# A change to a kernel

A Trainium2 kernel in Tile for eight cores. Each change is traced through the code before it is run; then its result is given, and at the end why.

## The inputs

From the reference program:

~~~python
kernel_name = 'mk_macaron_d1_jaxref_r4_2dcbd9'
~~~

The reference program's inputs, by name, type and shape, before any split over the cores:

~~~text
L0_attn_x: bfloat16 [8, 512, 512]
L0_attn_Wq: bfloat16 [512, 1024]
L0_attn_Wk: bfloat16 [512, 256]
L0_attn_Wv: bfloat16 [512, 128]
L0_attn_Wo: bfloat16 [512, 512]
L0_attn_lq1: bfloat16 [16, 32]
L0_attn_lq2: bfloat16 [16, 32]
L0_attn_lk1: bfloat16 [16, 32]
L0_attn_lk2: bfloat16 [16, 32]
L0_attn_rms_w: bfloat16 [32]
L0_ffn_router_w: bfloat16 [512, 16]
L0_ffn_router_b: bfloat16 [16]
L0_ffn_expert_w: bfloat16 [512, 512]
L0_ffn_expert_b: bfloat16 [512]
~~~

## The kernel

This version passes the check below. Parts that the changes do not touch are left out, as marked.

~~~python
import contextlib
import numpy as np
import ml_dtypes
import concourse.tile as tile
import concourse.bass as bass
from concourse import mybir
from concourse.libnrt import PhysicalAddress, get_dma_mask_from_physical, logical_to_physical_core_id
F32 = mybir.dt.float32
F16 = mybir.dt.float16
BF16 = mybir.dt.bfloat16
I32 = mybir.dt.int32
ALU = mybir.AluOpType
ACTF = mybir.ActivationFunctionType
# ... lines 14 to 16 left out
LAM_INIT = 0.8 - 0.6 * float(np.exp(-0.3 * 0))
NEG = -1e30
# ... lines 19 to 21 left out
def _consts():
    p = np.arange(128)
    ident = np.eye(128, dtype=np.float32)
    sel32 = (p[:, None] % 32 == p[None, :] % 32).astype(np.float32)
    m32 = np.where(np.arange(32)[None, :] > (p[:, None] % 32), NEG, 0.0).astype(np.float32)
    ones = np.ones((128, 128), np.float32)
# ... lines 28 to 34 stand in the diff
    for t in range(4):
        for q in range(128):
            ang = np.float32(128 * t + q) * np.broadcast_to(theta, (2, 2, 16))
            rope[q, t, 0] = np.cos(ang).reshape(-1)
            rope[q, t, 1] = (np.sin(ang) * sign).reshape(-1)
    rope = rope.reshape(128, 512).astype(np.float16)
    e_ = p // 64
    part = (p // 16) % 4
    thr = p % 16
    k16 = np.arange(16)
    selr = np.zeros((128, 256), np.float32)
    for r2 in range(2):
        for k in range(16):
            R, e = k // 2, k % 2
            selr[k, r2 * 128:(r2 + 1) * 128] = ((e_ == e) & (part * 2 + r2 == R))
    blk = (e_[:, None] == e_[None, :]).astype(np.float32)
    oht = (thr[:, None] == k16[None, :]).astype(np.float32)
    ohe = (e_[:, None] == np.arange(2)[None, :]).astype(np.float32)
    pick = np.zeros((128, 128), np.float32)
    pick[0, :] = 1
    pick[64, :] = 1
    lamsel = np.zeros((128, 128), np.float32)
    lamoh = np.zeros((128, 4), np.float32)
# ... lines 58 to 64 left out
    ci = np.zeros((128, 8), np.int32)
# ... lines 66 to 68 left out
def kernel(tc, ins, outs):
# ... lines 70 to 80 left out
    with contextlib.ExitStack() as es:
        P1 = es.enter_context(tc.sbuf_pool(name="persist", bufs=1))
        W = es.enter_context(tc.sbuf_pool(name="work", bufs=2))
        W4 = es.enter_context(tc.sbuf_pool(name="work4", bufs=4))
        PE_ = es.enter_context(tc.psum_pool(name="pse", bufs=4))
        PD = es.enter_context(tc.psum_pool(name="psd", bufs=2))
        PM = es.enter_context(tc.psum_pool(name="psm", bufs=1))
        x_sb = P1.tile([128, 4, 512], BF16, name="x_sb")
        cb = P1.tile([128, cb_np.shape[1]], BF16, name="cb")
        nc.sync.dma_start(out=cb[:, 0:128], in_=cb_d[:, 0:128])
        for t in range(4):
            (nc.scalar if t % 2 else nc.sync).dma_start(out=x_sb[:, t, :], in_=x_in[0][128 * t:128 * t + 128, :])
        rw = P1.tile([128, 4, 16], BF16, name="rw")
        nc.scalar.dma_start(out=rw[:], in_=ins["L0_ffn_router_w"].rearrange("(c p) n -> p c n", p=128))
        rb = P1.tile([1, 16], BF16, name="rb")
        nc.scalar.dma_start(out=rb[:], in_=ins["L0_ffn_router_b"].rearrange("(o n) -> o n", o=1))
        warm = P1.tile([1, 2], F32, name="warm")
        nc.vector.memset(warm[:], 0.0)
        nc.scalar.activation(warm[:, 1:2], warm[:, 0:1], ACTF.Exp)
        nc.sync.dma_start(out=cb[:, 128:256], in_=cb_d[:, 128:256])
        cf = P1.tile([128, cf_np.shape[1]], F32, name="cf")
        nc.sync.dma_start(out=cf[:], in_=cf_d[:])
# ... lines 103 to 109 stand in the diff
        nc.sync.dma_start(out=rope[:], in_=rope_d[:].rearrange("p (t s n) -> p t s n", t=4, s=2))
        We_t = P1.tile([128, 4096], BF16, name="We", tag="We")
        We = We_t[:, 0:2048].rearrange("p (c n) -> p c n", c=4)
        nc.sync.dma_start(out=We, in_=ins["L0_ffn_expert_w"].rearrange("(c p) n -> p c n", p=128))
        be = P1.tile([1, 512], BF16, name="be")
        nc.sync.dma_start(out=be[:], in_=ins["L0_ffn_expert_b"].rearrange("(o n) -> o n", o=1))
        cs = P1.tile([16, 388], F32, name="cs")
        nc.sync.dma_start(out=cs[:], in_=cs_d[:])
        ci = P1.tile([128, 8], I32, name="ci")
        nc.sync.dma_start(out=ci[:], in_=ci_d[:])
        c16 = P1.tile([128, 144], F16, name="c16")
        nc.sync.dma_start(out=c16[:], in_=c16_d[:])
        nc.sync.dma_start(out=cb[:, 256:], in_=cb_d[:, 256:])
        lq = P1.tile([16, 4, 32], BF16, name="lq")
        for i, nm in enumerate(["lq1", "lk1", "lq2", "lk2"]):
            nc.sync.dma_start(out=lq[:, i, :], in_=ins["L0_attn_" + nm][:, :])
        Wo = P1.tile([128, 4, 512], BF16, name="Wo")
        rmsw = P1.tile([128, 1], BF16, name="rmsw")
        for g in range(4):
            nc.sync.dma_start(out=Wo[32 * g:32 * g + 32, :, :],
                              in_=ins["L0_attn_Wo"][128 * g:128 * g + 128, :].rearrange("(h d) n -> d h n", h=4))
            nc.sync.dma_start(out=rmsw[32 * g:32 * g + 32, :], in_=ins["L0_attn_rms_w"].rearrange("(d o) -> d o", o=1))
        ident = cb[:, 0:128]
        ones = cb[:, 128:256]
# ... lines 134 to 140 stand in the diff
        ohe = cf[:, 132:134]
        pick = cf[:, 134:262]
        m32f = cf[:, 262:294]
        selr = cs[:, 0:256]
# ... lines 145 to 147 left out
        state = {}
        def weight_prep():
            csr_ps = PM.tile([128, 16], F32, name="csr_ps", tag="mm")
            for c in range(4):
                nc.tensor.matmul(csr_ps[:], ones, rw[:, c, :], start=(c == 0), stop=(c == 3))
            rb_ps = PM.tile([128, 16], F32, name="rb_ps", tag="mm")
            nc.tensor.matmul(rb_ps[:], ones[0:1, :], rb[:], start=True, stop=True)
            csr = P1.tile([128, 16], F32, name="csr")
            nc.vector.tensor_scalar(out=csr[:], in0=csr_ps[:], scalar1=-1.0, scalar2=None, op0=ALU.mult)
# ... lines 157 to 204 stand in the diff
            mv = P1.tile([128, 4, 2], F32, name="mv" + tag)
            ve = P1.tile([128, 4], F32, name="ve" + tag)
            rstd = P1.tile([128, 4], F32, name="rstd" + tag)
            def f(t, src):
                nc.vector.bn_stats(st[:, t, :], src)
                nc.vector.bn_aggr(mv[:, t, :], st[:, t, :])
                nc.gpsimd.tensor_scalar(out=ve[:, t:t + 1], in0=mv[:, t, 1:2], scalar1=1e-5, scalar2=None, op0=ALU.add)
                nc.gpsimd.tensor_tensor(out=rstd[:, t:t + 1], in0=ve[:, t:t + 1], in1=mhalf[:, 0:1], op=ALU.pow)
            return f, mv, rstd
        def transpose_tile(sb, dst, t, eng):
            tp = PM.tile([128, 4, 128], BF16, name="tp", tag="mm")
            for c in range(4):
                nc.tensor.transpose(tp[:, c, :], sb[:, c * 128:(c + 1) * 128], ident)
            if eng is nc.scalar:
                eng.copy(dst[:, :, t * 128:(t + 1) * 128], tp[:])
            else:
                eng.tensor_copy(dst[:, :, t * 128:(t + 1) * 128], tp[:])
        class FFN:
            def __init__(self, tag):
# ... lines 224 to 253 stand in the diff
                nc.vector.tensor_reduce(out=mx[:], in_=l2[:], axis=AX.X, op=ALU.max, negate=True)
                ex = W.tile([128, 16], F32, name="lexp")
                sm = W.tile([128, 1], F32, name="lsm")
                nc.scalar.activation(ex[:], l2[:], ACTF.Exp, bias=mx[:], scale=1.0, accum_out=sm[:])
                yield
# ... lines 259 to 275 stand in the diff
                    (sem,) = cc.sems
                    inc = cc.remote_dma_broadcast_einops(self.recv[:], self.ST[:], remote_sem=sem, rearrange="R (S e) t -> S (R e) t")
                    cc.wait_inc(sem, inc, acquire=[self.recv[:]])
            def select(self, fill=lambda where: None):
                tag, recv = self.tag, self.recv
                vps = [PE_.tile([128, 512], F32, name="vps%d" % i, tag="en")[:] for i in range(2)]
# ... lines 282 to 285 left out
                nc.scalar.copy(vals_t[:, 512:1024], vps[1])
# ... lines 287 to 292 left out
                for r in range(NR):
                    s = 26 - 4 * r
                    th = ci[:, 0:1] if r == 0 else thr_i[:, r:r + 1]
                    junk = P1.tile([128, 1024], BF16, name="junk")
                    cnt = W.tile([128, 1], F16, name="cnt")
                    nc.vector.tensor_scalar(out=junk[:], in0=vals, scalar1=th.bitcast(F32), scalar2=0.0,
                                            op0=ALU.is_ge, op1=ALU.add, accum_out=cnt[:])
# ... lines 300 to 327 left out
                fill("wait")
# ... lines 329 to 331 left out
                nc.vector.tensor_tensor(out=ge[:], in0=ge[:], in1=self.Sx[:], op=ALU.mult)
                self.w = P1.tile([128, 4], F32, name="w" + tag)
                nc.vector.tensor_reduce(out=self.w[:], in_=ge[:], axis=AX.X, op=ALU.add)
        ET = mybir.EngineType
        manual = contextlib.ExitStack()
        manual.enter_context(tc.manual_schedule(engines={ET.PE, ET.Activation, ET.DVE, ET.Pool}))
        f1 = FFN("f1")
        st, mv, rstd = f1.st, f1.mv, f1.rstd
        xrT = P1.tile([128, 4, 512], BF16, name="xrT", tag="xrT")
        lg = PM.tile([128, 4, 16], F32, name="lg1", tag="at")
# ... lines 342 to 344 left out
        for t in seq:
            nc.vector.bn_stats(st[:, t, :], x_sb[:, t, :])
            nc.vector.bn_aggr(mv[:, t, :], st[:, t, :])
            tp = PE_.tile([128, 4, 128], BF16, name="tpx", tag="en")
            for c in range(4):
                nc.tensor.transpose(tp[:, c, :], x_sb[:, t, c * 128:(c + 1) * 128], ident)
            nc.scalar.copy(xrT[:, :, t * 128:(t + 1) * 128], tp[:])
        weight_prep()
        csr, rbb = state["csr"], state["rbb"]
        for t in seq:
            for c in range(4):
# ... lines 356 to 361 stand in the diff
        def norm(eng, t):
            eng.tensor_scalar(out=xn[:, t, :], in0=x_sb[:, t, :], scalar1=mv[:, t, 0:1], scalar2=rstd[:, t:t + 1], op0=ALU.subtract, op1=ALU.mult)
        l1 = W.tile([128, 4, 16], F32, name="l1a")
        nc.vector.tensor_tensor(out=l1[:], in0=csr[:].unsqueeze(1).broadcast_to([128, 4, 16]), in1=b16(mv[:, :, 0]), op=ALU.mult)
        nc.vector.tensor_tensor(out=l1[:], in0=lg[:], in1=l1[:], op=ALU.add)
        nc.vector.tensor_tensor(out=l1[:], in0=l1[:], in1=b16(rstd[:]), op=ALU.mult)
        nc.vector.tensor_tensor(out=l1[:], in0=l1[:], in1=rbb[:].unsqueeze(1).broadcast_to([128, 4, 16]), op=ALU.add)
        mx = W.tile([128, 4], F32, name="mx4")
# ... lines 370 to 375 stand in the diff
        nc.vector.reciprocal(sm[:], sm[:])
        nc.vector.tensor_tensor(out=f1.Sx[:], in0=f1.Sx[:], in1=b16(sm[:]), op=ALU.mult)
        stp = PM.tile([16, 4, 128], F32, name="stp1", tag="mm")
        for t in range(4):
            nc.tensor.transpose(stp[:, t, :], f1.Sx[:, t, :], identf)
        sv = stp[:].rearrange("e t n -> e (t n)")
        nc.vector.tensor_copy(f1.ST[:, 0:256], sv[:, 0:256])
        nc.scalar.copy(f1.ST[:, 256:512], sv[:, 256:512])
        f1.exchange()
        xnT = P1.tile([128, 4, 512], BF16, name="xnT")
        ycT = P1.tile([128, 4, 512], BF16, name="ycT", tag="xrT")
# ... lines 387 to 392 stand in the diff
            tp = PD.tile([128, 4, 128], BF16, name="tpf", tag="dT")
            for c in range(4):
                nc.tensor.transpose(tp[:, c, :], src[:, c * 128:(c + 1) * 128], ident)
            nc.scalar.copy(dst[:, :, t * 128:(t + 1) * 128], tp[:])
        for t in range(1, 4):
# ... lines 398 to 403 stand in the diff
            T = ycT if part else xnT
            if ci == 0:
# ... lines 406 to 414 stand in the diff
                               ps[:].rearrange("p (m i w) -> p m w i", i=16, w=2))
            else:
# ... lines 417 to 422 stand in the diff
            return ap[:, 0:16, :].rearrange("p (g h) (a e) -> p a g h e", g=4, a=2)[:, a]
        def k4(ap):
            return ap[:, 16:20, :].rearrange("p g (a e) -> p g a e", a=2)
        def rope1(part, t):
            T1 = W.tile([128, 20, 64], F16, name="T1", bufs=3)
            T2 = W.tile([128, 20, 64], F16, name="T2", bufs=3)
            Ts[part, t] = T1, T2
            nc.vector.tensor_tensor(out=T1[:], in0=Rs[part, t][:], in1=rope[:, t, 0, :].unsqueeze(1).broadcast_to([128, 20, 64]), op=ALU.mult)
        def rope2(part, t):
            R = Rs.pop((part, t))
            T1, T2 = Ts.pop((part, t))
            sin = rope[:, t, 1, :].rearrange("p (a w i) -> p a w i", a=2, w=2)
            for w in range(2):
                nc.vector.tensor_tensor(out=half(T2[:], w), in0=half(R[:], 1 - w), in1=sin[:, :, w, :].unsqueeze(1).broadcast_to([128, 20, 2, 16]), op=ALU.mult)
            eng = nc.vector if (part, t) == (1, 3) else nc.gpsimd
            for a in range(2):
                eng.tensor_tensor(out=AB[:, part, t, 0:1024].rearrange("p (a h g e) -> p a g h e", a=2, h=4, g=4)[:, a], in0=q4(T1[:], a), in1=q4(T2[:], a), op=ALU.add)
            eng.tensor_tensor(out=AB[:, part, t, 1024:1280].rearrange("p (a g e) -> p g a e", a=2, g=4), in0=k4(T1[:]), in1=k4(T2[:]), op=ALU.add)
        def expert1(t):
            u = PD.tile([128, 512], F32, name="u1", tag="dT")
            for c in range(4):
                nc.tensor.matmul(u[:], xnT[:, c, t * 128:(t + 1) * 128], We[:, c, :], start=(c == 0), stop=False)
            nc.tensor.matmul(u[:], ones[0:1, :], be[:], start=False, stop=True)
            nc.scalar.activation(y1[:, t, :], u[:], ACTF.Copy, scale=0.5, accum_out=sy[:, 0, t:t + 1])
            sqj = W.tile([128, 512], BF16, name="sqj")
# ... lines 448 to 454 stand in the diff
            nc.vector.tensor_tensor_reduce(out=cvj[:], in0=xn[:, t, :], in1=ycs[t][:], scale=1.0, scalar=0.0, op0=ALU.mult, op1=ALU.add, accum_out=cov[:, t:t + 1])
        peq, dvq, done = [], [], set()
        def P(name, need, f, *a):
            peq.append((name, need, f, a))
        def V(name, need, f, *a):
            dvq.append((name, need, f, a))
# ... lines 461 to 468 stand in the diff
            P("U%d" % t, None, expert1, t)
# ... lines 470 to 481 stand in the diff
                return False
            dvq.pop(0)
            f(*a)
            done.add(name)
            return True
        def run_p():
            name, need, f, a = peq[0]
            while need and need not in done:
                if not run_v():
                    raise RuntimeError(name)
            peq.pop(0)
            f(*a)
            done.add(name)
        def lagged(k):
# ... lines 496 to 498 left out
            if need and (need not in done or need in recent[-k:]):
                return False
            return run_v()
        recent = []
        def beat(npe, ndv, lag=1):
            for _ in range(npe):
# ... lines 505 to 524 stand in the diff
        nc.gpsimd.tensor_tensor(out=vy[:], in0=my[:], in1=my[:], op=ALU.mult)
        sqm = P1.tile([128, 4], F32, name="sqm")
        nc.gpsimd.tensor_scalar(out=sqm[:], in0=sy[:, 1, :], scalar1=1.0 / 512, scalar2=None, op0=ALU.mult)
        nc.gpsimd.tensor_tensor(out=vy[:], in0=sqm[:], in1=vy[:], op=ALU.subtract)
# ... lines 529 to 531 left out
        nc.vector.tensor_tensor(out=al[:, 0, :], in0=vy[:], in1=f1.w[:], op=ALU.mult)
        nc.vector.tensor_tensor(out=al[:, 0, :], in0=al[:, 0, :], in1=cov[:], op=ALU.add)
        nc.vector.tensor_tensor(out=al[:, 0, :], in0=al[:, 0, :], in1=f1.w[:], op=ALU.mult)
        nc.vector.tensor_tensor(out=al[:, 0, :], in0=al[:, 0, :], in1=vxe[:], op=ALU.add)
        nc.gpsimd.tensor_tensor(out=al[:, 0, :], in0=al[:, 0, :], in1=mhalf[:, 0:4], op=ALU.pow)
        nc.vector.tensor_tensor(out=al[:, 1, :], in0=al[:, 0, :], in1=stdx[:], op=ALU.mult)
        nc.vector.tensor_tensor(out=al[:, 2, :], in0=al[:, 0, :], in1=f1.w[:], op=ALU.mult)
        qT = P1.tile([128, 2, 16, 4, 32], F16, name="qT")
        kz, vt, lam = state["kz"], state["vt"], state["lam"]
# ... lines 541 to 544 left out
        def combine(t):
            ps = PE_.tile([128, 2, 128], F32, name="ck", tag="en")
            for a in range(2):
                for i in range(2):
                    nc.tensor.matmul(ps[:, a, :], AB[:, i, t, 1024 + 128 * a:1152 + 128 * a], dgx[:, t, i, :], start=(i == 0), stop=(i == 1))
            for g in range(4):
                pg = slice(32 * g, 32 * g + 32)
                nc.scalar.copy(kz[pg, g, :, 128 * t:128 * t + 128], ps[pg, :, :])
            for a in range(2):
                ps = PE_.tile([128, 4, 128], F32, name="cq", tag="en")
                for h in range(4):
                    o = 512 * a + 128 * h
                    for i in range(2):
                        nc.tensor.matmul(ps[:, h, :], AB[:, i, t, o:o + 128], dgx[:, t, i, :], start=(i == 0), stop=(i == 1))
                nc.vector.tensor_copy(qT[:, a, 4 * t:4 * t + 4, :, :], ps[:].rearrange("p h (j q) -> p j h q", q=32))
            ps = PE_.tile([128, 128], F32, name="cv", tag="en")
            for i in range(2):
                nc.tensor.matmul(ps[:], dgx[:, t, i, :], AB[:, i, t, 1280:1408], start=(i == 0), stop=(i == 1))
            nc.scalar.copy(vt[:, t, :, 0:32], ps[:].rearrange("p (g d) -> p g d", g=4))
# ... lines 564 to 569 stand in the diff
                yield
                nc.gpsimd.tensor_tensor(out=x1[:, t, :], in0=x1[:, t, :], in1=x_sb[:, t, :], op=ALU.add)
                yield
        x2 = P1.tile([128, 4, 512], F32, name="x2", tag="Wq")
        Z2all = P1.tile([128, 16, 4], F32, name="Z2all")
        Zall = P1.tile([128, 16, 4, 2], F32, name="Zall")
# ... lines 576 to 581 stand in the diff
        order_small = [j for j in order if j < 8]
        def ee_view(j):
            if j >= 8:
                o = ((15 - j) % 4) * 4096
# ... lines 586 to 591 left out
        def s1(j, gs):
# ... lines 593 to 595 left out
            if g0 == 0:
                J[j] = dict(nmx=W4.tile([128, 4, 2], F32, name="nmxf", bufs=8), ee=ee_view(j))
            d = J[j]
# ... lines 599 to 601 left out
            en = []
            for a in range(2):
                e = PE_.tile([128, k, 512 // k], F32, name="en", tag="en")
# ... lines 605 to 631 left out
        def prep_t(j, gs):
# ... lines 633 to 637 left out
            for i, g in enumerate(gs):
                nc.vector.tensor_scalar(out=t_[:, i, 0:npad], in0=d["ee"][:, g, 1, 0:npad], scalar1=d["rz"][:, g, 1:2], scalar2=d["nM"][:, g:g + 1], op0=ALU.mult, op1=ALU.add)
        def s2(j, gs):
            d = J[j]
# ... lines 642 to 644 left out
            dT = PD.tile([128, k, 4 // k, 128], F32, name="dT", tag="dT")
            d["PT%d" % gs[0]] = PT = W4.tile([128, k, 4 // k, 128], BF16, name="PT")
            for i, g in enumerate(gs):
                for ch in range(nch):
                    last = ch == nch - 1
                    cs = slice(128 * ch, 128 * ch + 128)
                    nc.tensor.matmul(dT[:, i, ch, :], ee[:, g, 0, cs], dg[:, g, :], start=True, stop=False)
                    nc.tensor.matmul(dT[:, i, ch, :], t_[:, i, cs], ident, start=False, stop=not last)
                    if last:
                        nc.tensor.matmul(dT[:, i, ch, :], mk[:, j % 4, :], ident, start=False, stop=True)
            nc.scalar.activation(PT[:, :, 0:nch, :], dT[:, :, 0:nch, :], ACTF.Exp)
        def s2b(j, gs):
            d = J[j]
# ... lines 658 to 664 stand in the diff
        def slow1(j, g):
            n = 32 * (j + 1)
            if g == 0:
                J[j] = dict(nmx=W4.tile([128, 4, 2], F32, name="nmx"), Z=W4.tile([128, 4, 2], F32, name="Z"), ee=[])
            d = J[j]
# ... lines 670 to 672 left out
            tiles = [PE_.tile([128, 512], F32, name="en", tag="en")[:, 0:n] for a in range(2)]
            for a in range(2):
                nc.tensor.matmul(tiles[a], qT[:, a, j, :, :].rearrange("p h q -> p (h q)"), kz[:, g, a, 0:n], start=True, stop=False)
                nc.tensor.matmul(tiles[a][:, n - 32:n], ident, m32, start=False, stop=True)
            for a in range(2):
                nc.vector.tensor_reduce(out=d["nmx"][:, g, a:a + 1], in_=tiles[a], axis=AX.X, op=ALU.max, negate=True)
            for a in range(2):
                nc.scalar.activation(ee[:, a, 0:n], tiles[a], ACTF.Exp, bias=d["nmx"][:, g, a:a + 1], scale=1.0, accum_out=d["Z"][:, g, a:a + 1])
            nc.gpsimd.tensor_tensor(out=ee[:, 0, n - 32:n], in0=ee[:, 0, n - 32:n], in1=m32f, op=ALU.add)
            d["ee"].append(ee)
        def slow_small(j):
            d = J[j]
            Z = d["Z"]
            d["rz"] = rz = W4.tile([128, 4, 2], F32, name="rz")
            nc.vector.reciprocal(rz[:], Z[:])
            d["c"] = c_ = W4.tile([128, 4], F32, name="cc_")
            zl = W4.tile([128, 4], F32, name="zl")
# ... lines 690 to 696 stand in the diff
            nch = (n + 127) // 128
            npad = nch * 128
            gi = g % 2
            if gi == 0:
                d["dT"] = PD.tile([128, 2, 4, 128], BF16, name="dT", tag="dT")
                d["PT"] = W.tile([128, 2, 4, 128], BF16, name="PTs", tag="R", bufs=3)
            dT, PT, ee, M, rz = d["dT"], d["PT"], d["ee"][g], d["M"], d["rz"]
            dd = W.tile([128, 512], BF16, name="dd", tag="T1", bufs=3)
            e1c = W.tile([128, 512], BF16, name="e1c", tag="T1", bufs=3)
            (nc.gpsimd if j < 8 else nc.vector).tensor_scalar(out=e1c[:, 0:n], in0=ee[:, 1, 0:n], scalar1=d["c"][:, g:g + 1], scalar2=None, op0=ALU.mult)
            nc.vector.tensor_tensor(out=dd[:, 0:n], in0=ee[:, 0, 0:n], in1=e1c[:, 0:n], op=ALU.subtract)
            nc.vector.tensor_reduce(out=M[:, g:g + 1], in_=dd[:, 0:n], axis=AX.X, op=ALU.max)
            dn = W.tile([128, 512], BF16, name="dn", tag="T2", bufs=3)
            if npad > n:
                nc.gpsimd.memset(dn[:, n:npad], NEG)
            nc.vector.tensor_scalar(out=dn[:, 0:n], in0=dd[:, 0:n], scalar1=M[:, g:g + 1], scalar2=rz[:, g, 0:1], op0=ALU.subtract, op1=ALU.mult)
            for ch in range(nch):
                nc.tensor.transpose(dT[:, gi, ch, :], dn[:, ch * 128:(ch + 1) * 128], ident)
            if gi == 1:
                nc.scalar.activation(PT[:, :, 0:nch, :], dT[:, :, 0:nch, :], ACTF.Exp)
                for k in range(2):
                    gg = g - 1 + k
                    for ch in range(nch):
                        nc.tensor.matmul(d["att"][:, gg, :], PT[:, k, ch, :], vt[:, ch, gg, :], start=(ch == 0), stop=(ch == nch - 1))
        T = {}
        def s3(j):
# ... lines 723 to 729 stand in the diff
                T[t] = [W.tile([128, 4, 4, 32], BF16, name="an"), 0]
            T[t][1] += 1
            done = T[t][1] == 4
            an = T[t][0]
            yield
            sq = W4.tile([128, 4, 32], F32, name="sq")
            nc.gpsimd.tensor_tensor(out=sq[:], in0=av[:, :, 0:32], in1=av[:, :, 0:32], op=ALU.mult)
            z2 = W4.tile([128, 4], F32, name="z2")
            nc.vector.scalar_tensor_tensor(out=z2[:], in0=av[:, :, 32], scalar=1e-8, in1=av[:, :, 32], op0=ALU.mult, op1=ALU.mult)
            yield
            ss = W4.tile([128, 4], F32, name="ss")
            nc.vector.tensor_reduce(out=ss[:], in_=sq[:], axis=AX.X, op=ALU.add)
            nc.vector.scalar_tensor_tensor(out=ss[:], in0=ss[:], scalar=1.0 / 32, in1=z2[:], op0=ALU.mult, op1=ALU.add)
            yield
            nc.gpsimd.tensor_tensor(out=ss[:], in0=ss[:], in1=mhalf[:, 0:4], op=ALU.pow)
            yield
            nc.vector.tensor_tensor(out=an[:, j % 4], in0=av[:, :, 0:32], in1=ss[:].unsqueeze(2).broadcast_to([128, 4, 32]), op=ALU.mult)
            if not done:
                return
            del T[t]
            yield "heavy"
            aT = PM.tile([128, 4, 4, 32], BF16, name="aT", tag="mm")
# ... lines 752 to 771 stand in the diff
                jg = wait_s2.pop(0)
                s2(*jg)
            else:
                jg = None
            if wait_av:
                j, gs = wait_av.pop(0)
                s2b(j, gs)
                if gs[-1] == 3:
                    tails.append(s3(j))
                    next(tails[-1])
# ... lines 782 to 791 left out
            for tl in list(tails):
                if tl in heavy:
                    continue
                r = next(tl, "end")
                if r is not None:
                    tails.remove(tl)
                if r == "heavy":
                    heavy.append(tl)
# ... lines 800 to 811 stand in the diff
            slot(2)
        manual.close()
        ok1 = W.tile([128, 128], F32, name="ok1")
        zf = Zall[:].rearrange("p a b c -> p (a b c)")
# ... lines 816 to 819 left out
        nc.vector.tensor_reduce(out=okc[:, 0:1], in_=ok1[:], axis=AX.X, op=ALU.add)
# ... lines 821 to 825 left out
        nc.vector.tensor_reduce(out=okc[:, 1:2], in_=ok2[:, 0], axis=AX.XY, op=ALU.add)
        okp = PM.tile([1, 2], F32, name="okp", tag="mm")
        nc.tensor.matmul(okp[:], onecol, okc[:], start=True, stop=True)
        oks = W.tile([1, 1], F32, name="oks")
        nc.vector.tensor_reduce(out=oks[:], in_=okp[:], axis=AX.X, op=ALU.add)
        bad = W.tile([1, 1], I32, name="bad")
        nc.vector.tensor_scalar(out=bad[:], in0=oks[:], scalar1=float(128 * 192) - 0.5, scalar2=None, op0=ALU.is_lt)
        badr = nc.values_load(bad[:], min_val=0, max_val=1)
        with tc.If(badr == 1):
            for j in range(17):
# ... lines 836 to 839 left out
                        slow2(j - 1, g)
                if j > 0:
                    for _ in s3(j - 1):
# ... lines 843 to 854 stand in the diff
                rank = arm.logical % 8
                if not rank:
                    cc.wait_entry_barrier(synchronizes=[every[:]])
# ... lines 858 to 869 left out
~~~

## The check

Each version is built for the chip and then run in the instruction-level simulator with its race detector on. The run must end, and the outputs must be finite and agree with the reference within bounds. A version can fail by a data race, a semaphore race, a deadlock, NaN or inf, wrong values, a read of memory that it has not written, or a refusal by the build. The simulator fills memory that was never written with NaN and refuses most reads of bytes that still belong to an earlier tile. Tile gives a tile its slot at its first write; tiles of one tag take their slots in the order in which the code first writes them, while other ready work may be reordered; a deadlock over slots is found when the kernel is built.

## Change 1, to the kernel above

~~~diff
--- before.py
+++ after.py
@@ -28,7 +28,7 @@
     mk = np.zeros((128, 4, 128), np.float32)
     for jj in range(4):
         mk[:, jj, :] = np.where(p[None, :] > 32 * jj + (p[:, None] % 32), NEG, 0.0)
-    cb = np.concatenate([ident, ones, sel32, m32, mk.reshape(128, 512), -ones / 512], axis=1).astype(ml_dtypes.bfloat16)
+    cb = np.concatenate([ident, ones, sel32, m32, mk.reshape(128, 512)], axis=1).astype(ml_dtypes.bfloat16)
     theta = (1.0 / 10000.0 ** (np.arange(0, 64, 2, dtype=np.float32) / 64)).astype(np.float32).reshape(2, 1, 16)
     sign = np.array([-1.0, 1.0], np.float32).reshape(1, 2, 1)
     rope = np.zeros((128, 4, 2, 64), np.float32)
@@ -103,7 +103,8 @@
         Wq = P1.tile([128, 4, 1024], BF16, name="Wq")
         for h in range(2):
             nc.sync.dma_start(out=Wq[:, :, 512 * h:512 * h + 512], in_=ins["L0_attn_Wq"][:, 512 * h:512 * h + 512].rearrange("(c p) n -> p c n", p=128))
-        Wkv = P1.tile([128, 4, 384], BF16, name="Wkv")
+        Wkv = P1.tile([128, 4, 400], BF16, name="Wkv")
+        nc.sync.dma_start(out=Wkv[:, :, 384:400], in_=ins["L0_ffn_router_w"].rearrange("(c p) n -> p c n", p=128))
         nc.sync.dma_start(out=Wkv[:, :, 0:256], in_=ins["L0_attn_Wk"].rearrange("(c p) n -> p c n", p=128))
         nc.sync.dma_start(out=Wkv[:, :, 256:384], in_=ins["L0_attn_Wv"].rearrange("(c p) n -> p c n", p=128))
         rope = P1.tile([128, 4, 2, 64], F16, name="rope")
@@ -134,7 +135,6 @@
         sel32 = cb[:, 256:384]
         m32 = cb[:, 384:416]
         mk = cb[:, 416:928].rearrange("p (j k) -> p j k", j=4)
-        avg = cb[:, 928:1056]
         onecol = cf[:, 294:295]
         mhalf = cf[:, 0:4]
         identf = cf[:, 4:132]
@@ -157,48 +157,37 @@
             rbb = P1.tile([128, 16], F32, name="rbb")
             nc.vector.tensor_copy(rbb[:], rb_ps[:])
             state["csr"], state["rbb"] = csr, rbb
-        def weight_prep2():
-            Wec = P1.tile([128, 4, 512], BF16, name="Wec")
-            for c in range(4):
-                w_ps = PE_.tile([128, 512], F32, name="w_ps", tag="en")
-                for k in range(4):
-                    nc.tensor.matmul(w_ps[:], avg, We[:, k, :], start=(k == 0), stop=False)
-                nc.tensor.matmul(w_ps[:], ident, We[:, c, :], start=False, stop=True)
-                nc.scalar.copy(Wec[:, c, :], w_ps[:])
-            be_ps = PM.tile([128, 512], F32, name="be_ps", tag="mm")
-            nc.tensor.matmul(be_ps[:], ones[0:1, :], be[:], start=True, stop=True)
-            beh = P1.tile([128, 512], F32, name="beh")
-            nc.scalar.mul(beh[:], be_ps[:], 0.5)
-            state["Wec"], state["beh"] = Wec, beh
         def attn_prep():
             vt = P1.tile([128, 4, 4, 33], BF16, name="vt")
             nc.gpsimd.memset(vt[:], 1.0)
             kz = P1.tile([128, 4, 2, 512], F16, name="kz")
             nc.gpsimd.memset(kz[:], 0.0)
             state.update(kz=kz, vt=vt)
-        def lambda_prep():
+        def lambda_steps():
+            rmsws = P1.tile([128, 1], F32, name="rmsws")
+            nc.gpsimd.tensor_scalar(out=rmsws[:], in0=rmsw[:], scalar1=float(1.0 - LAM_INIT), scalar2=None, op0=ALU.mult)
             lp = W.tile([16, 2, 32], F32, name="lp")
             nc.gpsimd.tensor_mul(lp[:, 0, :], lq[:, 0, :], lq[:, 1, :])
             nc.gpsimd.tensor_mul(lp[:, 1, :], lq[:, 2, :], lq[:, 3, :])
+            yield
             ls = W.tile([16, 2], F32, name="ls")
             nc.vector.tensor_reduce(out=ls[:], in_=lp[:], axis=AX.X, op=ALU.add)
             le = W.tile([16, 2], F32, name="le")
             nc.scalar.activation(le[:], ls[:], ACTF.Exp)
+            yield
             lamh = W.tile([16, 1], F32, name="lamh")
             nc.vector.scalar_tensor_tensor(out=lamh[:], in0=le[:, 0:1], scalar=LAM_INIT, in1=le[:, 1:2], op0=ALU.add, op1=ALU.subtract)
             lamr = W.tile([16, 4], F32, name="lamr")
             nc.vector.tensor_scalar(out=lamr[:], in0=lamoh[0:16, :], scalar1=lamh[:], scalar2=None, op0=ALU.mult)
-            lam_ps = PM.tile([128, 4], F32, name="lam_ps", tag="mm")
+            yield
+            lam_ps = PD.tile([128, 4], F32, name="lam_ps", tag="dT")
             nc.tensor.matmul(lam_ps[:], lamsel[0:16, :], lamr[:], start=True, stop=True)
             lam = P1.tile([128, 4], F32, name="lam")
             nc.vector.tensor_copy(lam[:], lam_ps[:])
             lamc = P1.tile([128, 4, 2], F32, name="lamc")
             nc.vector.memset(lamc[:], 1.0)
             nc.vector.tensor_scalar(out=lamc[:, :, 1], in0=lam[:], scalar1=-1.0, scalar2=None, op0=ALU.mult)
-            state["lamc"] = lamc
-            rmsws = P1.tile([128, 1], F32, name="rmsws")
-            nc.gpsimd.tensor_scalar(out=rmsws[:], in0=rmsw[:], scalar1=float(1.0 - LAM_INIT), scalar2=None, op0=ALU.mult)
-            state.update(lam=lam, rmsws=rmsws)
+            state.update(lam=lam, rmsws=rmsws, lamc=lamc)
         def stats(tag):
             st = P1.tile([128, 4, 6], F32, name="st" + tag)
             state["st" + tag] = st
@@ -224,30 +213,12 @@
                 self.tag = tag
                 self.sf, self.mv, self.rstd = stats(tag)
                 self.st = state["st" + tag]
-                if tag == "f2":
-                    self.hl = P1.tile([128, 4, 2, 4, 128], BF16, name="hl" + tag, tag="We")
                 self.Sx = P1.tile([128, 4, 16], F32, name="Sx" + tag)
                 self.ST = P1.tile([16, 512], F32, name="ST" + tag, tag="ST")
-                self.rh = P1.tile([128, 4], F32, name="rh" + tag)
-            def pre(self, *args):
-                for _ in self.pre_steps(*args):
-                    pass
-            def pre_steps(self, t, src, hi, lo, eng):
-                tp = PM.tile([128, 2, 4, 128], BF16, name="tp2", tag="mm")
-                for i, sb in enumerate((hi, lo)):
-                    for c in range(4):
-                        nc.tensor.transpose(tp[:, i, c, :], sb[:, c * 128:(c + 1) * 128], ident)
-                self.sf(t, src)
+            def pre_steps(self, t, l0):
+                l1 = W.tile([128, 16], F32, name="l1")
+                nc.vector.scalar_tensor_tensor(out=l1[:], in0=state["csr"][:], scalar=self.mv[:, t, 0:1], in1=l0, op0=ALU.mult, op1=ALU.add)
                 yield
-                nc.vector.tensor_copy(self.hl[:, t], tp[:])
-                lts = [self.hl[:, t, i, c, :] for i in range(2) for c in range(4)]
-                yield
-                lg = PM.tile([128, 16], F32, name="lg", tag="mm")
-                for i, l in enumerate(lts):
-                    nc.tensor.matmul(lg[:], l, rw[:, i % 4, :], start=(i == 0), stop=(i == len(lts) - 1))
-                yield
-                l1 = W.tile([128, 16], F32, name="l1")
-                nc.vector.scalar_tensor_tensor(out=l1[:], in0=state["csr"][:], scalar=self.mv[:, t, 0:1], in1=lg[:], op0=ALU.mult, op1=ALU.add)
                 l2 = W.tile([128, 16], F32, name="l2")
                 nc.vector.scalar_tensor_tensor(out=l2[:], in0=l1[:], scalar=self.rstd[:, t:t + 1], in1=state["rbb"][:], op0=ALU.mult, op1=ALU.add)
                 mx = W.tile([128, 1], F32, name="lmx")
@@ -259,17 +230,20 @@
                 rs = W.tile([128, 1], F32, name="lrs")
                 nc.vector.reciprocal(rs[:], sm[:])
                 nc.vector.tensor_scalar(out=self.Sx[:, t, :], in0=ex[:], scalar1=rs[:], scalar2=None, op0=ALU.mult)
-                stp = PM.tile([16, 128], F32, name="stp", tag="mm")
-                nc.tensor.transpose(stp[:], self.Sx[:, t, :], identf)
+                stp = atb[0:16, 384:512]
+                nc.tensor.transpose(stp, self.Sx[:, t, :], identf)
                 yield
-                nc.vector.tensor_copy(self.ST[:, t * 128:(t + 1) * 128], stp[:])
+                nc.vector.tensor_copy(self.ST[:, t * 128:(t + 1) * 128], stp)
+            def normed(self, t):
+                nc.gpsimd.tensor_scalar(out=self.xn[:, t, :], in0=self.x[:, t, :], scalar1=self.mv[:, t, 0:1], scalar2=self.rstd[:, t:t + 1], op0=ALU.subtract, op1=ALU.mult)
+            def turned(self, t):
+                tr(self.xn[:, t, :], self.xT, t)
             def expert(self, t):
-                nc.gpsimd.tensor_scalar(out=self.rh[:, t:t + 1], in0=self.rstd[:, t:t + 1], scalar1=0.5, scalar2=None, op0=ALU.mult)
-                u = PM.tile([128, 512], F32, name="u", tag="mm")
+                u = PE_.tile([128, 512], F32, name="u", tag="en")
                 for c in range(4):
-                    nc.tensor.matmul(u[:], self.hl[:, t, 0, c, :], state["Wec"][:, c, :], start=(c == 0), stop=(c == 3))
-                nc.scalar.activation(self.y[:, t, :], u[:], ACTF.Copy, scale=self.rh[:, t:t + 1])
-                nc.gpsimd.tensor_tensor(out=self.y[:, t, :], in0=self.y[:, t, :], in1=state["beh"][:], op=ALU.add)
+                    nc.tensor.matmul(u[:], self.xT[:, c, t * 128:(t + 1) * 128], We[:, c, :], start=(c == 0), stop=False)
+                nc.tensor.matmul(u[:], ones[0:1, :], be[:], start=False, stop=True)
+                nc.scalar.mul(self.y[:, t, :], u[:], 0.5)
             def exchange(self):
                 self.recv = P1.tile([16, 512], F32, name="recv" + self.tag, tag="recv")
                 with tc.collective(replica_groups=RG, shared_outs=[self.recv[:]], sems=1) as cc:
@@ -356,6 +330,11 @@
                 nc.tensor.matmul(lg[:, t, :], xrT[:, c, t * 128:(t + 1) * 128], rw[:, c, :], start=(c == 0), stop=(c == 3))
         nc.vector.tensor_scalar(out=vxe[:], in0=mv[:, :, 1], scalar1=1e-5, scalar2=None, op0=ALU.add)
         nc.gpsimd.tensor_tensor(out=rstd[:], in0=vxe[:], in1=mhalf[:, 0:4], op=ALU.pow)
+        def keep_warm(n):
+            wps = PD.tile([128, 512], F32, name="wps", tag="dT")
+            for i in range(n):
+                nc.tensor.matmul(wps[:], ident, x_sb[:, i % 4, :], start=True, stop=True)
+        keep_warm(7)
         def b16(ap):
             return ap.unsqueeze(2).broadcast_to([128, 4, 16])
         xn = P1.tile([128, 4, 512], BF16, name="xn1", tag="x1a")
@@ -370,6 +349,8 @@
         nc.vector.tensor_reduce(out=mx[:], in_=l1[:], axis=AX.X, op=ALU.max)
         nc.vector.tensor_tensor(out=l1[:], in0=l1[:], in1=b16(mx[:]), op=ALU.subtract)
         nc.scalar.activation(f1.Sx[:], l1[:], ACTF.Exp)
+        lgr = P1.tile([128, 4, 16], F32, name="lgr")
+        nc.scalar.copy(lgr[:], lg[:])
         norm(nc.vector, 0)
         sm = W.tile([128, 4], F32, name="sm4")
         nc.vector.tensor_reduce(out=sm[:], in_=f1.Sx[:], axis=AX.X, op=ALU.add)
@@ -387,6 +368,7 @@
         AB = P1.tile([128, 2, 4, 1408], F16, name="AB", tag="AB")
         y1 = P1.tile([128, 4, 512], F32, name="y1", tag="y")
         cov = P1.tile([128, 4], F32, name="cov")
+        yr = P1.tile([128, 4, 16], F32, name="yr")
         sy = P1.tile([128, 2, 4], F32, name="sy")
         my = P1.tile([128, 4], F32, name="my")
         def tr(src, dst, t):
@@ -398,6 +380,7 @@
             norm(nc.vector, t)
         for t in range(4):
             tr(xn[:, t, :], xnT, t)
+        keep_warm(3)
         attn_prep()
         Rs, Ts, ycs = {}, {}, {}
         def proj(part, t, ci):
@@ -406,9 +389,9 @@
                 Rs[part, t] = W.tile([128, 20, 64], F16, name="R", bufs=3)
             R = Rs[part, t]
             ps = PE_.tile([128, 512], F32, name="pj", tag="en")
-            wn = 384 if ci == 2 else 512
+            wn = 400 if ci == 2 else 512
             for c in range(4):
-                wt = Wkv[:, c, :] if ci == 2 else Wq[:, c, 512 * ci:512 * ci + 512]
+                wt = Wkv[:, c, 0:wn] if ci == 2 else Wq[:, c, 512 * ci:512 * ci + 512]
                 nc.tensor.matmul(ps[:, 0:wn], T[:, c, t * 128:(t + 1) * 128], wt, start=(c == 0), stop=(c == 3))
             if ci < 2:
                 nc.scalar.copy(R[:, 8 * ci:8 * ci + 8, :].rearrange("p h (a w i) -> p (h a) w i", a=2, w=2),
@@ -417,6 +400,8 @@
                 nc.scalar.mul(R[:, 16:20, :].rearrange("p h (a w i) -> p (h a) w i", a=2, w=2),
                               ps[:, 0:256].rearrange("p (m i w) -> p m w i", i=16, w=2), float(1.0 / np.sqrt(D)))
                 nc.scalar.copy(AB[:, part, t, 1280:1408], ps[:, 256:384])
+                if part:
+                    nc.scalar.copy(yr[:, t, :], ps[:, 384:400])
         def half(ap, w):
             return ap.rearrange("p h (a w i) -> p h a w i", a=2, w=2)[:, :, :, w, :]
         def q4(ap, a):
@@ -448,7 +433,7 @@
             nc.scalar.activation(sqj[:], u[:], ACTF.Square, scale=0.5, accum_out=sy[:, 1, t:t + 1])
         def centre(t):
             nc.vector.tensor_scalar(out=my[:, t:t + 1], in0=sy[:, 0, t:t + 1], scalar1=1.0 / 512, scalar2=None, op0=ALU.mult)
-            ycs[t] = W.tile([128, 512], BF16, name="yc")
+            ycs[t] = W.tile([128, 512], BF16, name="yc", bufs=4)
             nc.vector.tensor_scalar(out=ycs[t][:], in0=y1[:, t, :], scalar1=my[:, t:t + 1], scalar2=None, op0=ALU.subtract)
         def covar(t):
             cvj = W.tile([128, 512], BF16, name="cvj")
@@ -461,8 +446,9 @@
         def pA(t):
             for i in range(3):
                 P("A%d%d" % (t, i), None, proj, 0, t, i)
+        def pC(t):
+            P("c%d" % t, "yc%d" % t, lambda: tr(ycs[t][:], ycT, t))
         def pB(t):
-            P("c%d" % t, "yc%d" % t, lambda: tr(ycs[t][:], ycT, t))
             for i in range(3):
                 P("B%d%d" % (t, i), None, proj, 1, t, i)
         def pU(t):
@@ -470,12 +456,18 @@
         def vR(p, t):
             V("R%d%d" % (p, t), "AB"[p] + "%d2" % t, rope1, p, t)
             V("S%d%d" % (p, t), None, rope2, p, t)
+        def vA(t):
+            vR(0, t)
+        def vB(t):
+            vR(1, t)
         def vY(t):
             V("yc%d" % t, "U%d" % t, centre, t)
         def vC(t):
             V("cv%d" % t, "U%d" % t, covar, t)
-        pA(0); pA(1); pU(0); pA(2); pU(1); pA(3); pB(0); pU(2); pB(1); pU(3); pB(2); pB(3)
-        vR(0, 0); vR(0, 1); vY(0); vR(0, 2); vC(0); vY(1); vR(0, 3); vC(1); vR(1, 0); vY(2); vC(2); vR(1, 1); vY(3); vC(3); vR(1, 2); vR(1, 3)
+        for f, a in ((pA, 0), (pA, 1), (pU, 0), (pU, 1), (pU, 2), (pC, 0), (pU, 3), (pC, 1), (pA, 2), (pC, 2), (pB, 0), (pC, 3), (pA, 3), (pB, 1), (pB, 2), (pB, 3)):
+            f(a)
+        for f, a in ((vA, 0), (vA, 1), (vY, 0), (vY, 1), (vY, 2), (vY, 3), (vA, 2), (vC, 0), (vB, 0), (vC, 1), (vA, 3), (vC, 2), (vB, 1), (vC, 3), (vB, 2), (vB, 3)):
+            f(a)
         def run_v():
             name, need, f, a = dvq[0]
             if need and need not in done:
@@ -505,20 +497,23 @@
                 if peq:
                     recent.append(peq[0][0])
                     run_p()
+                    if peq and peq[0][0][0] == "c" and peq[0][1] in done:
+                        run_p()
             for _ in range(ndv):
                 lagged(lag)
         def fill(where):
             if where == "wait":
-                lambda_prep()
                 while peq:
                     beat(1, 1)
                 while dvq:
                     run_v()
-                weight_prep2()
             else:
+                next(lams, None)
                 beat(2, 2, 2)
-        while peq[0][0] != "A20":
+        while peq[0][0] != "U2":
             beat(1, 1)
+        lams = lambda_steps()
+        next(lams)
         f1.select(fill)
         nc.gpsimd.tensor_tensor(out=stdx[:], in0=vxe[:], in1=rstd[:], op=ALU.mult)
         vy = P1.tile([128, 4], F32, name="vy")
@@ -564,6 +559,29 @@
         for t in range(4):
             combine(t)
         x1 = y1
+        nbase = P1.tile([128, 4, 16], F32, name="nbase")
+        WoT = P1.tile([128, 4, 4, 128], BF16, name="WoT", tag="xrT")
+        Wor = P1.tile([128, 4, 16], BF16, name="Wor")
+        def router_side():
+            nb = W.tile([128, 4, 16], F32, name="nb")
+            for t in range(4):
+                nc.vector.scalar_tensor_tensor(out=nb[:, t, :], in0=csr[:], scalar=my[:, t:t + 1], in1=yr[:, t, :], op0=ALU.mult, op1=ALU.subtract)
+            for t in range(4):
+                nc.vector.scalar_tensor_tensor(out=nbase[:, t, :], in0=nb[:, t, :], scalar=f1.w[:, t:t + 1], in1=lgr[:, t, :], op0=ALU.mult, op1=ALU.subtract)
+            yield
+            for h in range(4):
+                tp = PM.tile([128, 4, 128], BF16, name="tpw", tag="mm")
+                for c in range(4):
+                    nc.tensor.transpose(tp[:, c, :], Wo[:, h, 128 * c:128 * c + 128], ident)
+                yield
+                nc.vector.tensor_copy(WoT[:, h], tp[:])
+                yield
+            wps = PM.tile([128, 4, 16], F32, name="wor_ps", tag="mm")
+            for h in range(4):
+                for c in range(4):
+                    nc.tensor.matmul(wps[:, h, :], WoT[:, h, c, :], rw[:, c, :], start=(c == 0), stop=(c == 3))
+            yield
+            nc.vector.tensor_copy(Wor[:], wps[:])
         def residual():
             for t in range(4):
                 nc.gpsimd.tensor_scalar(out=x1[:, t, :], in0=y1[:, t, :], scalar1=f1.w[:, t:t + 1], scalar2=None, op0=ALU.mult)
@@ -576,6 +594,12 @@
         lamc = state["lamc"]
         f2 = FFN("f2")
         J = {}
+        atb = PM.tile([128, 512], F32, name="atb", tag="at")
+        slots = [0]
+        def att_view():
+            slots[0] ^= 1
+            o = 132 * slots[0]
+            return atb[:, o:o + 132].rearrange("p (g d) -> p g d", g=4)
         eeb = P1.tile([128, 16384], BF16, name="eeb", tag="big")
         ees = P1.tile([128, 8192], BF16, name="ees", tag="AB")
         order = [15, 7, 14, 6, 13, 5, 4, 12, 3, 11, 2, 10, 1, 0, 9, 8]
@@ -658,7 +682,7 @@
             nch = (j + 4) // 4
             PT = d["PT%d" % gs[0]]
             if gs[0] == 0:
-                d["att"] = PM.tile([128, 4, 33], F32, name="att_ps", tag="at", bufs=1)
+                d["att"] = att_view()
             for i, g in enumerate(gs):
                 for ch in range(nch):
                     nc.tensor.matmul(d["att"][:, g, :], PT[:, i, ch, :], vt[:, ch, g, :], start=(ch == 0), stop=(ch == nch - 1))
@@ -690,7 +714,7 @@
             nc.gpsimd.tensor_tensor(out=zl[:], in0=Z[:, :, 0], in1=lam[:], op=ALU.mult)
             nc.gpsimd.tensor_tensor(out=c_[:], in0=zl[:], in1=rz[:, :, 1], op=ALU.mult)
             d["M"] = W4.tile([128, 4], F32, name="M")
-            d["att"] = PM.tile([128, 4, 33], F32, name="att_ps", tag="at", bufs=1)
+            d["att"] = att_view()
         def slow2(j, g):
             d = J[j]
             n = 32 * (j + 1)
@@ -723,7 +747,7 @@
             t = j // 4
             av_t = W4.tile([128, 4, 33], F32, name="av")
             av = av_t[:]
-            nc.vector.tensor_copy(av, J[j]["att"][:])
+            nc.vector.tensor_copy(av, J[j]["att"])
             nc.gpsimd.tensor_copy(Z2all[:, j, :], av[:, :, 32])
             del J[j]
             if t not in T:
@@ -752,20 +776,23 @@
             for jj in range(4):
                 nc.tensor.transpose(aT[:, jj, :, :].rearrange("p h q -> p (h q)"), an[:, jj, :, :].rearrange("p g d -> p (g d)"), ident)
             yield
-            aTs = W.tile([128, 4, 4, 32], BF16, name="aTs", tag="yc")
+            aTs = W.tile([128, 4, 4, 32], BF16, name="aTs", tag="yc", bufs=4)
             nc.vector.tensor_scalar(out=aTs[:].rearrange("p h j q -> p j h q"), in0=aT[:], scalar1=state["rmsws"][:], scalar2=None, op0=ALU.mult)
             yield
+            lg2 = atb[:, 264 + 16 * (t % 2):280 + 16 * (t % 2)]
+            for h in range(4):
+                nc.tensor.matmul(lg2, aTs[:, h, :, :].rearrange("p j q -> p (j q)"), Wor[:, h, :], start=(h == 0), stop=(h == 3))
             op = PM.tile([128, 512], F32, name="op", tag="mm")
             for h in range(4):
                 nc.tensor.matmul(op[:], aTs[:, h, :, :].rearrange("p j q -> p (j q)"), Wo[:, h, :], start=(h == 0), stop=(h == 3))
             yield
+            l0 = W.tile([128, 16], F32, name="l0")
+            nc.vector.tensor_tensor(out=l0[:], in0=lg2, in1=nbase[:, t, :], op=ALU.subtract)
             nc.vector.tensor_tensor(out=x2[:, t, :], in0=op[:], in1=x1[:, t, :], op=ALU.add)
-            hi = W.tile([128, 512], BF16, name="hi", tag="T1", bufs=3)
-            nc.scalar.copy(hi[:], x2[:, t, :])
-            lo = W.tile([128, 512], BF16, name="lo", tag="T2", bufs=3)
-            nc.gpsimd.tensor_tensor(out=lo[:], in0=x2[:, t, :], in1=hi[:], op=ALU.subtract)
-            yield
-            yield from f2.pre_steps(t, x2[:, t, :], hi, lo, nc.vector)
+            yield
+            f2.sf(t, x2[:, t, :])
+            yield
+            yield from f2.pre_steps(t, l0[:])
         wait_small, wait_s2, wait_av, tails, heavy = [], [], [], [], []
         def slot(k=1):
             if wait_s2:
@@ -800,12 +827,13 @@
             for _ in range(max(k, min(len(heavy), 2))):
                 if heavy and next(heavy[0], "end") == "end":
                     heavy.pop(0)
-        side = residual()
+        side, side2 = residual(), router_side()
         for j in order:
             for u in units(j):
                 s1(j, u)
                 slot()
                 next(side, None)
+                next(side2, None)
                 if u[-1] == 3:
                     wait_small.append([j, 0])
         while wait_small or wait_s2 or wait_av or tails or heavy:
@@ -843,12 +871,29 @@
                         pass
                 if j < 16:
                     slow_small(j)
+        manual = contextlib.ExitStack()
+        manual.enter_context(tc.manual_schedule(engines={ET.PE, ET.Activation, ET.DVE, ET.Pool}))
         f2.exchange()
         f2.y = P1.tile([128, 4, 512], F32, name="yf2", tag="AB")
-        f2.select(lambda r: f2.expert(r) if r != "wait" and r < 4 else None)
+        f2.x = x2
+        f2.xn = P1.tile([128, 4, 512], BF16, name="xn2", tag="x1a")
+        f2.xT = P1.tile([128, 4, 512], BF16, name="xnT2", tag="xrT")
+        for t in range(2):
+            f2.normed(t)
+        def fill2(r):
+            if r == "wait":
+                return
+            if r < 2:
+                f2.normed(r + 2)
+            if r < 4:
+                f2.turned(r)
+            if 1 <= r < 5:
+                f2.expert(r - 1)
+        f2.select(fill2)
         x3 = P1.tile([128, 4, 512], BF16, name="x3", tag="x_sb")
         for t in range(4):
             nc.vector.scalar_tensor_tensor(out=x3[:, t, :], in0=f2.y[:, t, :], scalar=f2.w[:, t:t + 1], in1=x2[:, t, :], op0=ALU.mult, op1=ALU.add)
+        manual.close()
         every = P1.tile([128, 8, 4, 512], BF16, name="every", tag="big")
         with tc.collective(replica_groups=RG, shared_outs=[every[:]], sems=4) as cc:
             for arm in tc.SwitchCoreId([mybir.EngineType.Pool]):
~~~

### Trace

1. The diff, in order.
 - `cb` drops 128 columns, and `avg` goes with them.
 - `Wkv` becomes 400 wide, with the router weights DMAed to columns 384:400.
 - `weight_prep2` (`Wec`, `beh`) is removed.
 - `lambda_prep` becomes the generator `lambda_steps`, and `lam_ps` moves from tag "mm" to PD "dT".
 - `FFN` loses `hl` and `rh`. `pre_steps` takes ready logits, and `stp` becomes a view of `atb`. `normed` and `turned` are new, and `expert` uses `We` and tag "en".
 - `keep_warm`, `lgr` and `yr` are new, and tag "yc" gets 4 slots.
 - The work queues are reordered, and `beat` may run one extra "c" item.
 - `router_side` is new (`nbase`, `WoT` in tag "xrT", `Wor`).
 - `atb`, with `att_view`, replaces `att_ps`. `lg2` and `l0` replace the hi/lo split.
 - The second FFN runs under a new manual schedule with `fill2`.

2. Removed names. `avg`, `Wec`, `beh`, `hl` and `rh` had their readers in `weight_prep2`, `pre_steps` and the old `expert`, which all change. The last `cb` column still used is 927, in `mk`, so the shorter `cb` suffices. `lam`, `rmsws` and `lamc` are now stored at the fourth `next(lams)`: one comes before `select`, the rest come from `fill` on rounds. `s = 26 - 4 * r` describes a search four bits at a time. The value of `NR` is left out, but three rounds would stop at bit 18, far too coarse a search.

3. PSUM space. PE_ has 4 banks, PD 2, PM "mm" 1 and "at" 1, for 8 in all. `wps` and `atb` are each 512 fp32, one bank exactly. SBUF loses 4096 B (`Wec`) and 2048 B (`beh`); it gains about 2 KiB for "yc" and under 2 KiB of small tiles. Nothing grows.

4. Queue order. `peq` is A00..A02, A10..A12, U0, U1, U2, c0, U3, c1, A2x, c2, B0x, c3, A3x, B1x, B2x, B3x. The loop `while peq[0][0] != "U2"` cannot skip U2, because the extra run in `beat` takes only "c" names. Item c0 needs yc0, and `dvq` before it holds R00, S00, R01, S01, whose needs A02 and A12 are done, as is U0. Item c3 needs yc3, which needs U3, run before c1. `run_p` therefore never raises here. B0 to B3 read `ycT` after c0 to c3 respectively.

5. Could the 3-slot "R" tag lock up? Writes come as A0, A1, A2, B0, A3, B1, B2, B3, and the rope steps consume in the same order. B0 takes the slot of A0, released by S00, which waits for nothing later. B2 takes B0's slot, freed by S10; ahead of S10 on DVE are Y0..Y3, A2 and C0, whose inputs U0..U3 and A22 are issued earlier. No cycle forms. Tag "yc" holds four `ycs` tiles before the first covar, which is exactly its 4 slots.

6. The algebra of the new logits. `csr` is minus the column sum of `rw`. `nb = csr*my - yr`, with `yr` the product of centred y and `rw`, so `nb` is minus y·rw. `nbase = nb*w - lgr`, and `l0 = lg2 - nbase` gives attention·rw + w·y·rw + x·rw, the router product of `x2`. `pre_steps` then adds `csr*mean` as before. `lgr` is copied from `lg` by ScalarE before `atb` takes the slot. `Wor` is Wo[gd, h, :]·rw: `tpw` puts n on partitions, and `WoT[:, h, c, :]` as the stationary operand contracts over n. The shapes hold. Rounding shifts: bf16 `yc` and `Wor` replace hi/lo, so a token near the selection threshold might flip. The bounds are not printed; the attention path already used bf16 `aTs` and `Wo`.

7. One bank shared by `att_view` (0:132, 132:264), `lg2` (264:296) and `stp` (384:512 on 16 partitions). Does one group's start flag spoil another? The Trainium skill's PSUM page says `first_mm` clears the bits of the whole bank × quadrants, not the data, so only an open group is harmed. In `s2b` the chunks of each g are issued back to back. The four `lg2` matmuls sit in one generator step. `stp` is one transpose. PE keeps emission order under the manual schedule, and that skill's TensorE page gives MATMULs program order. No group is open when another starts. DVE reads of the bank against PE writes lie within one tile, where same-bank accesses of two engines are ordered, so no collision arises. A third `att_view` reuses columns after `tensor_copy(av, ...)`, issued in the first step of `s3`; that order is tracked.

8. Could "mm" (1 slot) lock up? `router_side` yields between the `tpw` transposes and their copy. If `aT` were issued there with its DVE reader ahead of the `tpw` copy, DVE would wait on PE and PE on DVE. The eleventh `next(side2)` ends the generator. By `dT` of shape [k, 4 // k, 128], j≥8 has 3 or 4 chunks, so one g per unit and four units; j of 4 to 7 has at least two. Units for 15, 7, 14 number 10 or more, so side2 ends around the first unit of j=6. The first heavy tail needs j=7, 6, 5, 4 all attended. The windows never meet. `Wor` and `nbase` are therefore also written before the first `lg2` and `l0`.

9. Tag "xrT": `xrT`, `ycT`, `WoT`, `xnT2` are written in that order. `ycT` is last read by the B items, all drained in `fill("wait")`; `WoT` is last read at `wor_ps`. Tag "x1a": `xn1` is last read by covar, long before `xn2`. `yf2` in "AB" follows `ees`, as it did before.

10. Second FFN. `normed(0)` and `normed(1)` run before `select`, 2 and 3 at r=0 and r=1. `turned(r)` runs for r<4 and `expert(r-1)` for r=1..4, after `turned(r-1)`. This needs five rounds; at four rounds bit 14 would be the finest, too coarse to separate 4096 scores, so five or more is the consistent reading, with the line itself left out. `We` now stays in its slot, because `hl` no longer takes it. `normed` on GpSimd touches only SBUF. `u` is read by ScalarE.

11. Operands. `l0` and the first `pre_steps` line take at most one PSUM tensor each. `keep_warm` writes a tile nobody reads, and the later user of that slot follows on PE. The `Wkv` DMAs fill all 400 columns. In the slow path `s3` reads `nbase` and `Wor`, written before the branch.

12. Weighing. The riskiest access is the shared `atb` bank, closed by the contiguous groups in `s2b` and in the `lg2` loop; next is "mm", closed by side2 ending before any heavy tail. What remains is rounding at the selection and the unseen `NR`. The forecast is a pass.

Verdict before the run: it passes the check (chance of passing: 75 in 100).

### Result

The version passed the check.

## Why change 1 passed

A near version deadlocked:

~~~text
concourse.bass_interp.DeadlockException: Deadlock detected!
Tile lam_ps_495 (needed by I-496, InstMatmult from kernel.py::184) is waiting for a slot of tag 'mm' of pool 'psm' (bufs=1); all of that tag's slots are held by tot_491.
If the tiles on a line above must be live at the same time, raise bufs= for their tag or give some of them another tag.
Core 0, ins I-498, InstTensorCopy from kernel.py::186 deadlocked waiting for instruction I-496, InstMatmult from kernel.py::184 to complete in instruction I-498
Core 0, ins I-500, InstMemset from kernel.py::188 deadlocked waiting for instruction I-498, InstTensorCopy from kernel.py::186 to start in instruction I-500
[cut]
~~~

From that version to this one:

~~~diff
--- before.py
+++ after.py
@@ -181,5 +181,5 @@
             nc.vector.tensor_scalar(out=lamr[:], in0=lamoh[0:16, :], scalar1=lamh[:], scalar2=None, op0=ALU.mult)
             yield
-            lam_ps = PM.tile([128, 4], F32, name="lam_ps", tag="mm")
+            lam_ps = PD.tile([128, 4], F32, name="lam_ps", tag="dT")
             nc.tensor.matmul(lam_ps[:], lamsel[0:16, :], lamr[:], start=True, stop=True)
             lam = P1.tile([128, 4], F32, name="lam")
@@ -228,5 +228,7 @@
                 nc.scalar.activation(ex[:], l2[:], ACTF.Exp, bias=mx[:], scale=1.0, accum_out=sm[:])
                 yield
-                nc.vector.tensor_scalar(out=self.Sx[:, t, :], in0=ex[:], scalar1=sm[:], scalar2=None, op0=ALU.divide)
+                rs = W.tile([128, 1], F32, name="lrs")
+                nc.vector.reciprocal(rs[:], sm[:])
+                nc.vector.tensor_scalar(out=self.Sx[:, t, :], in0=ex[:], scalar1=rs[:], scalar2=None, op0=ALU.mult)
                 stp = atb[0:16, 384:512]
                 nc.tensor.transpose(stp, self.Sx[:, t, :], identf)
~~~

The easiest place to break is the last part of `lambda_steps`. After one `next(lams)` before `f1.select(fill)`, the fourth advance comes from `next(lams, None)` in `fill`, that is, inside `select`. It emits the `lam_ps` matmul and, right behind it, `nc.vector.tensor_copy(lam[:], lam_ps[:])`.

The near version gave `lam_ps` `tag="mm"` of `psm`, which has one slot. Its message says that slot was held by `tot_491`. So I-496 could not start, the DVE copy I-498 waited for I-496, and the memset I-500 waited for I-498. The instruction that would release `tot` is not printed; likely it is emitted after the `fill` call and so stands behind I-498 on DVE, whose order the manual schedule fixes.

The passing line is `lam_ps = PD.tile([128, 4], F32, name="lam_ps", tag="dT")`. `PD` has two slots, and its users inside `fill`, `u1` and `tpf`, are written and read within one call. The kernel before the change already ran such items during `select`, so at least one of the two `dT` slots is free at a fill there.

That earlier kernel also had `lam_ps` in "mm", but in `lambda_prep`, called whole at `fill("wait")`. What protected it is likely that no `tot` was live there; those lines are left out.

The rule comes from the message: tiles live together need separate slots or tags.

On a chip. No chip run of this version is shown, and a pass in the simulator leaves that open.

The trace in hindsight. The forecast was right, but the trace never tested the access that had just broken. Step 1 lists the move of `lam_ps` to "dT" and step 2 counts its four advances, yet step 8 asks whether "mm" can lock up only for `router_side` and the tails, and step 12 names `atb` and "mm" as the risks. Steps 4, 5, 7 and 8 do close real risks.

Step 2 and step 10 rest on the unprinted `NR`, and step 8 takes its unit counts from the `dT` shape because those lines are left out. The pass settles the doubt in step 6 about selection flips for the inputs tested, and the round counts.

To carry over. When a one-shot helper becomes a generator stepped from inside another routine, check for each PSUM tile it writes which tiles of the same tag the host routine holds across the step, above all with one slot and a fixed engine order.
